# A change to a kernel

A Trainium2 kernel in Tile for eight cores. Each change is traced through the code before it is run; then its result is given, and at the end why.

## The inputs

From the reference program:

~~~python
kernel_name = 'mk_hybrid_d1_jaxref_r8_31123a'
~~~

The reference program's inputs, by name, type and shape, before any split over the cores:

~~~text
L0_attn_a_x: bfloat16 [8, 1024, 128]
L0_attn_a_Wqkv: bfloat16 [384, 128]
L0_attn_a_bqkv: bfloat16 [384]
L0_attn_a_gq: bfloat16 [128]
L0_attn_a_gk: bfloat16 [128]
L0_attn_a_Wout: bfloat16 [128, 128]
L0_attn_a_bout: bfloat16 [128]
L0_attn_a_gout: bfloat16 [128]
L0_attn_b_time_decay: bfloat16 [128]
L0_attn_b_time_first: bfloat16 [128]
L0_attn_b_time_mix_k: bfloat16 [1, 1, 128]
L0_attn_b_time_mix_v: bfloat16 [1, 1, 128]
L0_attn_b_time_mix_r: bfloat16 [1, 1, 128]
L0_attn_b_Wk: bfloat16 [128, 128]
L0_attn_b_Wv: bfloat16 [128, 128]
L0_attn_b_Wr: bfloat16 [128, 128]
L0_attn_b_Wo: bfloat16 [128, 128]
L0_ffn_Wr: bfloat16 [8, 128]
L0_ffn_br: bfloat16 [8]
L0_ffn_Wl1: bfloat16 [8, 128, 512]
L0_ffn_bl1: bfloat16 [8, 512]
L0_ffn_Wl2: bfloat16 [8, 256, 128]
L0_ffn_bl2: bfloat16 [8, 128]
L0_ffn_biases_N: bfloat16 [8]
~~~

## The kernel

This version passes the check below.

~~~python
import math
import numpy as np
import concourse.bass as bass
import concourse.tile as tile
from concourse import mybir
FP = mybir.dt.float32
BF = mybir.dt.bfloat16
HF = mybir.dt.float16
ALU = mybir.AluOpType
ACT = mybir.ActivationFunctionType
AX = mybir.AxisListType
PS = bass.MemoryType.PSUM
ET = mybir.EngineType
T = 1024
D = 128
CH = 256
NC = T // CH
NE = 8
LN_EPS = 1e-5
RMS_EPS = 1.1920929e-07
EPS_LIN = 1e-6
def input_shard_spec():
    return {"L0_attn_a_x": (("core_a", "core_b", "hbm"), None, None)}
def _tables():
    inv = 1.0 / 10000.0 ** (np.arange(0, 8, 2, dtype=np.float32) / 8.0)
    fr = np.outer(np.arange(T, dtype=np.float32), inv)
    cos8 = np.repeat(np.cos(fr), 2, axis=1)
    sin8 = np.repeat(np.sin(fr), 2, axis=1)
    sin8[:, 0::2] *= -1.0
    order = np.arange(T).reshape(NC, 128, 2).transpose(0, 2, 1).reshape(T)
    cos8, sin8 = cos8[order], sin8[order]
    cosT = np.tile(cos8.T, (16, 1))
    sinT = np.tile(sin8.T, (16, 1))
    tm = np.concatenate([cos8, sin8], axis=1).reshape(8, 128, 16).transpose(1, 0, 2).reshape(128, 128)
    ident = np.eye(128)
    bm = np.kron(np.eye(16), np.ones((8, 8)))
    early = np.concatenate([ident, tm], axis=1).astype(np.float16)
    late = np.concatenate([cosT, sinT, bm], axis=1).astype(np.float16)
    return early, late
def kernel(tc, ins, outs):
    nc = tc.nc
    g = {k[3:]: h[tuple(slice(None) for _ in h.shape)] for k, h in ins.items()}
    out = outs[0]
    early_np, late_np = _tables()
    c_early = nc.inline_tensor(early_np, name="earlyc")
    c_late = nc.inline_tensor(late_np, name="latec")
    from contextlib import ExitStack
    es = ExitStack()
    with es:
        cp = es.enter_context(tc.tile_pool(name="const", bufs=1))
        wp = es.enter_context(tc.tile_pool(name="work", bufs=2))
        pf = es.enter_context(tc.tile_pool(name="psumf", bufs=4, space=PS))
        pg = es.enter_context(tc.tile_pool(name="psumg", bufs=3, space=PS))
        py = es.enter_context(tc.tile_pool(name="psumy", bufs=1, space=PS))
        es.enter_context(tc.manual_schedule(engines={ET.Activation}))
        def psf(shape, name, dt=FP):
            return pf.tile(shape, dt, name=name, tag="f")
        def psg(shape, name, dt=FP):
            return pg.tile(shape, dt, name=name, tag="g")
        v, s, p, te, sy = nc.vector, nc.scalar, nc.gpsimd, nc.tensor, nc.sync
        def act(o, i, f, **kw):
            return s.activation(o, i, f, **kw)
        def tt(o, a, b, op, e=None):
            return (e or v).tensor_tensor(o, a, b, op)
        x_tm = cp.tile([128, 8, 128], BF, name="x_tm")
        xr = g["attn_a_x"][0].rearrange("(c p t) d -> p c (t d)", p=128, t=2)
        xv = x_tm[:].rearrange("p (c t) d -> p c (t d)", t=2)
        wq_n = cp.tile([128, 3, 128], BF, name="wq_n")
        early = cp.tile([128, 256], HF, name="early")
        gcol = cp.tile([128, 8], BF, name="gcol")
        bq_n = cp.tile([128, 3], BF, name="bq_n")
        late = cp.tile([128, 2 * T + 128], HF, name="late")
        sy.dma_start(xv[:, 0:2, :], xr[:, 0:2, :])
        s.dma_start(wq_n[:], g["attn_a_Wqkv"][:, :].rearrange("(j o) d -> o j d", o=128))
        sy.dma_start(early[:], c_early[:, :])
        s.dma_start(bq_n[:], g["attn_a_bqkv"].rearrange("(j o) -> o j", o=128))
        def col(e, j, vec):
            e.dma_start(gcol[:, j:j + 1], vec.rearrange("(p o) -> p o", o=1))
        col(s, 0, g["attn_a_gq"])
        col(sy, 1, g["attn_a_gk"])
        sy.dma_start(xv[:, 2:4, :], xr[:, 2:4, :])
        s.preload_act_table_set("natural_log_exp_and_others")
        sy.dma_start(late[:], c_late[:, :])
        wo_n = cp.tile([128, 128], BF, name="wo_n")
        brow = cp.tile([1, 2, 128], BF, name="brow")
        col(sy, 2, g["attn_a_gout"])
        sy.dma_start(wo_n[:], g["attn_a_Wout"][:, :])
        sy.dma_start(brow[:, 0, :], g["attn_a_bout"].rearrange("(o d) -> o d", o=1))
        sy.dma_start(brow[:, 1, :], g["attn_a_gout"].rearrange("(o d) -> o d", o=1))
        w1r = cp.tile([128, NE, 512], BF, name="w1r")
        w1b = cp.tile([128, NE, 512], BF, name="w1b")
        wl1 = g["ffn_Wl1"]
        for h in range(2):
            q = slice(4 * h, 4 * h + 4)
            sy.dma_start(w1r[:, q, :], wl1[q, :, :].rearrange("n d h -> d n h"))
            sy.dma_start(w1b[:, q, :], wl1[q, 127, :].partition_broadcast(128))
        wr_n = cp.tile([NE, 128], BF, name="wr_n")
        sy.dma_start(wr_n[:], g["ffn_Wr"][:, :])
        br_n = cp.tile([NE, 1], BF, name="br_n")
        sy.dma_start(br_n[:], g["ffn_br"].rearrange("(n o) -> n o", o=1))
        bN_bc = cp.tile([128, NE], BF, name="bN_bc")
        sy.dma_start(bN_bc[:], g["ffn_biases_N"].partition_broadcast(128))
        w2 = cp.tile([128, NE, 2, 128], BF, name="w2")
        sy.dma_start(w2[:], g["ffn_Wl2"][:, :, :].rearrange("n (k p) d -> p n k d", p=128))
        bl2 = cp.tile([NE, 128], BF, name="bl2")
        sy.dma_start(bl2[:], g["ffn_bl2"][:, :])
        wrk_n = cp.tile([128, 4, 128], BF, name="wrk_n")
        for j, nm in enumerate(("Wk", "Wv", "Wr", "Wo")):
            sy.dma_start(wrk_n[:, j, :], g["attn_b_" + nm][:, :])
        col(sy, 3, g["attn_b_time_decay"])
        col(sy, 4, g["attn_b_time_first"])
        col(sy, 5, g["attn_b_time_mix_k"][0, 0])
        col(sy, 6, g["attn_b_time_mix_v"][0, 0])
        col(sy, 7, g["attn_b_time_mix_r"][0, 0])
        identh = early[:, 0:128]
        tm = early[:, 128:256].rearrange("p (i e) -> p i e", e=16)
        cosT, sinT, bmask = late[:, 0:T], late[:, T:2 * T], late[:, 2 * T:]
        bc1 = cp.tile([128, 4], FP, name="bc1")
        for j, val in enumerate((LN_EPS, RMS_EPS, math.log(EPS_LIN), -0.5)):
            p.memset(bc1[:, j:j + 1], val)
        lneps, rmseps, lnel, nhalf = bc1[:, 0:1], bc1[:, 1:2], bc1[:, 2:3], bc1[:, 3:4]
        ones_r = cp.tile([1, 128], HF, name="ones_r")
        p.memset(ones_r[:], 1.0)
        mean_c = cp.tile([128, 1], HF, name="mean_c")
        p.memset(mean_c[:], 1.0 / 128.0)
        xsT = cp.tile([128, T + 1], HF, name="xsT")
        p.memset(xsT[:, 0:1], 0.0)
        PP = cp.tile([128, T + 1], FP, name="PPs")
        AA = cp.tile([128, T + 1], FP, name="AAs")
        BB = cp.tile([128, T + 1], FP, name="BBs")
        p.memset(PP[:, 0:1], -1e38)
        p.memset(AA[:, 0:1], 0.0)
        p.memset(BB[:, 0:1], 0.0)
        def rsqrt_act(o, i, scale, eps, n):
            t = wp.tile([128, n], FP, name="rst")
            act(t[:], i, ACT.Ln, scale=scale, bias=eps)
            act(o, t[:], ACT.Exp, scale=-0.5)
        def layernorm(xt, nt, ones, use_act, name):
            st = wp.tile([128, nt, 6], FP, name="bst" + name)
            mv = wp.tile([128, nt, 2], FP, name="bmv" + name)
            for t in range(nt):
                v.bn_stats(st[:, t, :], xt[:, t, :])
            for t in range(nt):
                v.bn_aggr(mv[:, t, :], st[:, t, :])
            rs = wp.tile([128, nt], FP, name="lrs" + name)
            if use_act:
                rsqrt_act(rs[:], mv[:, :, 1], 1.0, lneps, nt)
            else:
                ve = wp.tile([128, nt], FP, name="lve" + name)
                v.tensor_scalar(ve[:], mv[:, :, 1], LN_EPS, None, ALU.add)
                p.tensor_tensor(rs[:], ve[:], nhalf.to_broadcast([128, nt]), ALU.pow)
            xn = wp.tile([128, nt, 128], HF, name="xn" + name)
            w = 127 if ones else 128
            if ones:
                p.memset(xn[:, :, 127:128], 1.0)
            for t in range(nt):
                v.tensor_scalar(xn[:, t, 0:w], xt[:, t, 0:w], mv[:, t, 0:1], rs[:, t:t + 1], ALU.subtract, ALU.mult)
            return xn
        wq_m = cp.tile([128, 3, 128], HF, name="wq_m")
        tt(wq_m[:], wq_n[:], wq_n[:, :, 127:128].to_broadcast([128, 3, 128]), ALU.subtract)
        v.tensor_copy(wq_m[:, :, 127], bq_n[:])
        gcf = cp.tile([128, 8], FP, name="gcf")
        v.tensor_copy(gcf[:, 0:2], gcol[:, 0:2])
        wq_s = cp.tile([128, 2, 128], HF, name="wq_s")
        for j in range(2):
            v.tensor_scalar(wq_s[:, j, :], wq_m[:, j, :], gcf[:, j:j + 1], None, ALU.mult)
        wqT = cp.tile([128, 7, 128], HF, name="wqT")
        pw = psg([128, 5, 128], "pw", HF)
        for j in range(2):
            te.transpose(pw[:, j, :], wq_s[:, j, :], identh)
        for j in range(3):
            te.transpose(pw[:, 2 + j, :], wq_m[:, j, :], identh)
        pw4 = pw[:].rearrange("p j (i two) -> p j i two", two=2)
        wq4 = wqT[:].rearrange("p j (i two) -> p j i two", two=2)
        v.tensor_copy(wqT[:, 0:4:2, :], pw[:, 0:2, :])
        v.tensor_copy(wqT[:, 4:7, :], pw[:, 2:5, :])
        for h in range(2):
            act(wq4[:, 1:4:2, :, h], pw4[:, 0:2, :, 1 - h], ACT.Copy)
        qf = cp.tile([128, T], HF, name="qf")
        eps_row = cp.tile([1, T], HF, name="eps_row")
        psvk = py.tile([128, 129], FP, name="psvk", tag="y")
        xnA = [layernorm(x_tm[:, 4 * c:4 * c + 4, :], 4, True, True, "A") for c in range(2)]
        def attn1(c):
            cs = slice(c * 512, (c + 1) * 512)
            ts = slice(c * 4, (c + 1) * 4)
            pt = psg([128, 4, 128], "ptA", HF)
            for t in range(4):
                te.transpose(pt[:, t, :], xnA[c][:, t, :], identh)
            xT = wp.tile([128, 512], HF, name="xTa")
            act(xT[:], pt[:].rearrange("p a b -> p (a b)"), ACT.Copy)
            pku = psf([128, 4, 128], "pku")
            pk = psf([128, 4, 128], "pk")
            pkr = psf([128, 4, 128], "pkr")
            pv = psf([128, 4, 128], "pv")
            for o, j in ((pku, 5), (pk, 2), (pkr, 3), (pv, 6)):
                for t in range(4):
                    te.matmul(o[:, t, :], xT[:, t * 128:(t + 1) * 128], wqT[:, j, :], start=True, stop=True)
            pq = psg([128, 512], "pq")
            pqr = psg([128, 512], "pqr")
            pqu = psg([128, 512], "pqu")
            te.matmul(pqu[:], wqT[:, 4, :], xT[:], start=True, stop=True)
            te.matmul(pq[:], wqT[:, 0, :], xT[:], start=True, stop=True)
            te.matmul(pqr[:], wqT[:, 1, :], xT[:], start=True, stop=True)
            ssq = wp.tile([128, 4], FP, name="ssq")
            for t in range(4):
                junk = wp.tile([128, 128], BF, name="junk")
                act(junk[:], pku[:, t, :], ACT.Square, accum_out=ssq[:, t:t + 1])
            rk = wp.tile([128, 4], FP, name="rk")
            rsqrt_act(rk[:], ssq[:], 1.0 / 128.0, rmseps, 4)
            qsq = wp.tile([128, 512], HF, name="qsq")
            act(qsq[:], pqu[:], ACT.Square)
            k1 = wp.tile([128, 4, 128], HF, name="k1")
            k2 = wp.tile([128, 4, 128], HF, name="k2")
            for t in range(4):
                for o, i, e in ((k1, pk, 0), (k2, pkr, 8)):
                    tt(o[:, t, :].rearrange("p (h e) -> p h e", e=8), i[:, t, :].rearrange("p (h e) -> p h e", e=8),
                       tm[:, c * 4 + t:c * 4 + t + 1, e:e + 8].to_broadcast([128, 16, 8]), ALU.mult)
            kf = wp.tile([128, 4, 128], HF, name="kf")
            tt(k1[:], k1[:], k2[:], ALU.add)
            v.tensor_scalar(kf[:], k1[:], 0.0, None, ALU.max)
            vv = wp.tile([128, 4, 129], HF, name="vv")
            for t in range(4):
                act(vv[:, t, 0:128], pv[:, t, :], ACT.Copy, scale=rk[:, t:t + 1])
            v.tensor_copy(vv[:, :, 128], rk[:])
            for t in range(4):
                te.matmul(psvk[:], kf[:, t, :], vv[:, t, :], start=(c == 0 and t == 0), stop=(c == 1 and t == 3))
            q1 = wp.tile([128, 512], HF, name="q1")
            q2 = wp.tile([128, 512], HF, name="q2")
            tt(q1[:], pq[:], cosT[:, cs], ALU.mult)
            tt(q2[:], pqr[:], sinT[:, cs], ALU.mult)
            tt(q1[:], q1[:], q2[:], ALU.add)
            v.tensor_scalar(qf[:, cs], q1[:], 0.0, None, ALU.max)
            pms = psg([1, 512], "pms")
            te.matmul(pms[:], mean_c[:], qsq[:], start=True, stop=True)
            lnm = wp.tile([1, 512], FP, name="lnm")
            act(lnm[:], pms[:], ACT.Ln, bias=rmseps[0:1, :])
            act(eps_row[:, cs], lnm[:], ACT.Exp, scale=0.5, bias=lnel[0:1, :])
        attn1(0)
        attn1(1)
        v.tensor_copy(gcf[:, 2:3], gcol[:, 2:3])
        wo2 = cp.tile([128, 2, 128], HF, name="wo2")
        v.tensor_scalar(wo2[:, 1, :], wo_n[:], gcf[:, 2:3], None, ALU.mult)
        v.tensor_copy(wo2[:, 0, :], wo_n[:])
        pw = psg([128, 2, 128], "pwo", HF)
        te.transpose(pw[:, 0, :], wo2[:, 0, :], identh)
        te.transpose(pw[:, 1, :], wo2[:, 1, :], identh)
        woT = cp.tile([128, 2, 128], HF, name="woT")
        v.tensor_copy(woT[:], pw[:])
        brow2 = cp.tile([1, 2, 128], HF, name="brow2")
        v.tensor_copy(brow2[:, 0, :], brow[:, 0, :])
        v.tensor_mul(brow2[:, 1, :], brow[:, 0, :], brow[:, 1, :])
        wr_m = cp.tile([NE, 128], FP, name="wr_m")
        v.tensor_scalar(wr_m[:], wr_n[:], wr_n[:, 127:128], None, ALU.subtract)
        v.tensor_copy(wr_m[:, 127:128], br_n[:])
        identf = cp.tile([NE, NE], FP, name="identf")
        v.tensor_copy(identf[:], identh[0:NE, 0:NE])
        pwr = psg([128, NE], "pwr")
        te.transpose(pwr[:], wr_m[:], identf[:])
        wrT = cp.tile([128, 2, NE], HF, name="wrT")
        v.tensor_copy(wrT[:, 0, :], pwr[:])
        tt(wrT[:, 1, :], pwr[:], wrT[:, 0, :], ALU.subtract)
        Mb = cp.tile([128, 128], BF, name="Mb")
        Db = cp.tile([128, 128], BF, name="Db")
        ks = cp.tile([128, 1], FP, name="ks")
        tt(Mb[:], psvk[:, 0:128], bmask, ALU.mult)
        v.tensor_copy(ks[:], psvk[:, 128:129])
        v.tensor_scalar(Db[:], bmask, ks[:], None, ALU.mult)
        x1 = cp.tile([128, 8, 128], FP, name="x1")
        x2 = cp.tile([128, 8, 128], FP, name="x2")
        x3 = cp.tile([128, 8, 128], FP, name="x3")
        def attn2(c):
            cs = slice(c * 512, (c + 1) * 512)
            pN = psf([128, 512], "pN")
            pD = psf([128, 512], "pD")
            te.matmul(pD[:], Db[:], qf[:, cs], start=True, stop=False)
            te.matmul(pD[:], ones_r[:], eps_row[:, cs], start=False, stop=True)
            te.matmul(pN[:], Mb[:], qf[:, cs], start=True, stop=True)
            lnd = wp.tile([128, 512], FP, name="lnd")
            act(lnd[:], pD[:], ACT.Ln)
            rd = wp.tile([128, 512], FP, name="rd")
            act(rd[:], lnd[:], ACT.Exp, scale=-1.0)
            aT = wp.tile([128, 512], HF, name="aT")
            tt(aT[:], pN[:], rd[:], ALU.mult)
            po = psg([128, 4, 128], "po")
            pog = psg([128, 4, 128], "pog")
            for t in range(4):
                lt = aT[:, t * 128:(t + 1) * 128]
                te.matmul(po[:, t, :], lt, woT[:, 0, :], start=True, stop=False)
                te.matmul(po[:, t, :], ones_r[:], brow2[:, 0, :], start=False, stop=True)
                te.matmul(pog[:, t, :], lt, woT[:, 1, :], start=True, stop=False)
                te.matmul(pog[:, t, :], ones_r[:], brow2[:, 1, :], start=False, stop=True)
            ssq = wp.tile([128, 4], FP, name="ssq")
            for t in range(4):
                junk = wp.tile([128, 128], BF, name="junk")
                act(junk[:], po[:, t, :], ACT.Square, accum_out=ssq[:, t:t + 1])
            ro = wp.tile([128, 4], FP, name="ro")
            rsqrt_act(ro[:], ssq[:], 1.0 / 128.0, rmseps, 4)
            for t in range(4):
                i = c * 4 + t
                v.scalar_tensor_tensor(x1[:, i, :], pog[:, t, :], ro[:, t:t + 1], x_tm[:, i, :], ALU.mult, ALU.add)
        ew_dram = nc.dram_tensor("ew_dram", [8, NE, CH], HF)
        fstate = {}
        def ffn_pre(xin, c, idx, use_act=False):
            xt = xin[:, 2 * c:2 * c + 2, :]
            xn = layernorm(xt, 2, True, use_act, "F")
            yield
            pt = psg([128, 2, 128], "ptF", HF)
            for t in range(2):
                te.transpose(pt[:, t, :], xn[:, t, :], identh)
            xT = wp.tile([128, CH], HF, name="xTf", bufs=3)
            act(xT[:], pt[:].rearrange("p a b -> p (a b)"), ACT.Copy)
            yield
            psS = psg([128, 2, NE], "psS")
            for t in range(2):
                for h in range(2):
                    te.matmul(psS[:, t, :], xT[:, t * 128:(t + 1) * 128], wrT[:, h, :], start=(h == 0), stop=(h == 1))
            sh = [128, 2, NE]
            bc = lambda a: a.rearrange("p (t o) -> p t o", o=1).to_broadcast(sh)
            sel = wp.tile(sh, FP, name="sel")
            m8 = wp.tile(sh, FP, name="m8")
            ew = wp.tile(sh, HF, name="ew")
            tt(sel[:], psS[:], bN_bc[:].rearrange("p (o n) -> p o n", o=1).to_broadcast(sh), ALU.add)
            for t in range(2):
                v.max(m8[:, t, :], sel[:, t, :])
            yield
            mk = wp.tile(sh, FP, name="mk")
            ms = wp.tile(sh, FP, name="ms")
            S = wp.tile([128, 2], FP, name="Ssum")
            for t in range(2):
                v.tensor_scalar(mk[:, t, :], sel[:, t, :], m8[:, t, 1:2], 0.5, ALU.is_ge, ALU.mult)
            tt(ms[:], psS[:], mk[:], ALU.mult)
            v.tensor_reduce(S[:], ms[:], AX.X, ALU.add)
            d = wp.tile(sh, FP, name="dsc")
            tt(d[:], psS[:], bc(S[:]), ALU.subtract)
            yield
            if use_act:
                tt(d[:], d[:], mk[:], ALU.mult)
                act(d[:], d[:], ACT.Exp, scale=-4.0)
                v.tensor_scalar(d[:], d[:], 1.0, None, ALU.add)
                v.reciprocal(d[:], d[:])
                v.scalar_tensor_tensor(ew[:], d[:], 2.0, mk[:], ALU.mult, ALU.mult)
            else:
                act(d[:], d[:], ACT.Tanh)
                v.scalar_tensor_tensor(ew[:], d[:], 1.0, mk[:], ALU.add, ALU.mult)
            yield
            pe = psg([NE, 2, 128], "pe", HF)
            for t in range(2):
                te.transpose(pe[:, t, :], ew[:, t, :], identh)
            ewT = wp.tile([NE, CH], HF, name="ewT", bufs=3)
            v.tensor_copy(ewT[:], pe[:].rearrange("p a b -> p (a b)"))
            ewb = wp.tile([128, NE, CH], HF, name="ewb", bufs=3)
            sy.dma_start(ew_dram[idx], ewT[:])
            sy.dma_start(ewb[:], ew_dram[idx].partition_broadcast(128))
            yield
            xs = wp.tile([128, NE, CH], HF, name="xs", bufs=3)
            xb = lambda n: xT[:].rearrange("p (o k) -> p o k", o=1).to_broadcast([128, n, CH])
            tt(xs[:, 0:2, :], ewb[:, 0:2, :], xb(2), ALU.mult)
            for n in range(2, NE, 2):
                tt(xs[:, n:n + 2, :], ewb[:, n:n + 2, :], xb(2), ALU.mult, p)
            fstate[idx] = (xT, ewT, xs)
            yield
        def ffn_main(xin, dst, c, idx):
            xT, ewT, xs = fstate.pop(idx)
            psy = py.tile([128, 2, 128], FP, name="psy", tag="y")
            def second(n, hh):
                if n == 0:
                    for t in range(2):
                        te.matmul(psy[:, t, :], ewT[:, t * 128:(t + 1) * 128], bl2[:], start=(t == 0), stop=False)
                for hb in range(2):
                    for t in range(2):
                        te.matmul(psy[:, t, :], hh[:, hb, t * 128:(t + 1) * 128], w2[:, n, hb, :], start=False,
                                  stop=(n == NE - 1 and hb == 1 and t == 1))
            prev = None
            for n in range(NE):
                pa = psf([128, 2, CH], "pa")
                pb = psf([128, 2, CH], "pb")
                for hb in range(2):
                    te.matmul(pa[:, hb, :], w1[:, n, hb * 128:(hb + 1) * 128], xT[:], start=True, stop=True)
                for hb in range(2):
                    te.matmul(pb[:, hb, :], w1[:, n, 256 + hb * 128:256 + (hb + 1) * 128], xs[:, n, :], start=True, stop=True)
                if prev is not None:
                    second(n - 1, prev)
                sa = wp.tile([128, 2, CH], HF, name="sa", bufs=3)
                act(sa[:], pa[:], ACT.Silu)
                hh = wp.tile([128, 2, CH], BF, name="hh", bufs=3)
                tt(hh[:], pb[:], sa[:], ALU.mult)
                prev = hh
                yield
            second(NE - 1, prev)
            tt(dst[:, 2 * c:2 * c + 2, :], psy[:], xin[:, 2 * c:2 * c + 2, :], ALU.add)
        rstate = {}
        def rwkv_head(c):
            o = c * CH
            xn = layernorm(x2[:, 2 * c:2 * c + 2, :], 2, False, False, "R")
            yield
            pt = psg([128, 2, 128], "ptR", HF)
            for t in range(2):
                te.transpose(pt[:, t, :], xn[:, t, :], identh)
            act(xsT[:, 1 + o:1 + o + CH].rearrange("d (p t) -> d t p", t=2), pt[:], ACT.Copy)
            yield
            prv = psg([128, 2, CH], "prv")
            pk = psg([128, CH], "pkR")
            for q, j in ((pk[:], 0), (prv[:, 0, :], 2), (prv[:, 1, :], 1)):
                te.matmul(q, wrkT[:, 2 * j, :], xsT[:, 1 + o:1 + o + CH], start=True, stop=False)
                te.matmul(q, wrkT[:, 2 * j + 1, :], xsT[:, o:o + CH], start=False, stop=True)
            tr = wp.tile([128, CH], HF, name="trR")
            vh = wp.tile([128, CH], HF, name="vhR")
            act(tr[:], prv[:, 0, :], ACT.Tanh, scale=0.5)
            act(vh[:], prv[:, 1, :], ACT.Copy)
            yield
            v.tensor_tensor_scan(PP[:, 1 + o:1 + o + CH], wdec[:].to_broadcast([128, CH]), pk[:], PP[:, o:o + 1], ALU.add, ALU.max)
            z = wp.tile([128, CH], FP, name="zR")
            tt(z[:], PP[:, o:o + CH], pk[:], ALU.subtract)
            yield
            A = wp.tile([128, 2, CH], FP, name="argA")
            B = wp.tile([128, 2, CH], FP, name="argB")
            v.tensor_scalar(A[:, 0, :], z[:], wdec[:], 0.0, ALU.add, ALU.min)
            v.tensor_scalar(B[:, 0, :], z[:], wdec[:], 0.0, ALU.add, ALU.max)
            p.tensor_scalar(A[:, 1, :], z[:], negu[:], 0.0, ALU.add, ALU.min)
            p.tensor_scalar(B[:, 1, :], z[:], negu[:], 0.0, ALU.add, ALU.max)
            rstate[c] = (A, B, tr, vh)
            yield
        def rwkv_exp(c):
            A, B, tr, vh = rstate[c]
            E1 = wp.tile([128, 2, CH], HF, name="E1")
            E2 = wp.tile([128, 2, CH], HF, name="E2")
            act(E1[:], A[:], ACT.Exp)
            act(E2[:], B[:], ACT.Exp, scale=-1.0)
            rstate[c] = (E1, E2, tr, vh)
        def rwkv_mid(c):
            o = c * CH
            cur, prev = slice(1 + o, 1 + o + CH), slice(o, o + CH)
            E1, E2, tr, vh = rstate[c]
            kv = wp.tile([128, 2, CH], HF, name="kvR")
            tt(kv[:], E2[:], vh[:].rearrange("p (o k) -> p o k", o=1).to_broadcast([128, 2, CH]), ALU.mult)
            v.tensor_tensor_scan(BB[:, cur], E1[:, 0, :], E2[:, 0, :], BB[:, o:o + 1], ALU.mult, ALU.add)
            yield
            v.tensor_tensor_scan(AA[:, cur], E1[:, 0, :], kv[:, 0, :], AA[:, o:o + 1], ALU.mult, ALU.add)
            yield
            d = wp.tile([128, CH], FP, name="dR")
            num = wp.tile([128, CH], FP, name="numR")
            tt(d[:], E1[:, 1, :], BB[:, prev], ALU.mult, p)
            tt(num[:], E1[:, 1, :], AA[:, prev], ALU.mult, p)
            yield
            tt(d[:], d[:], E2[:, 1, :], ALU.add)
            tt(num[:], num[:], kv[:, 1, :], ALU.add)
            yield
            v.scalar_tensor_tensor(num[:], tr[:], 1.0, num[:], ALU.add, ALU.mult)
            rstate[c] = (d, num)
            yield
        def rwkv_tail(c):
            d, num = rstate[c]
            act(d[:], d[:], ACT.Ln, scale=2.0)
            ri = wp.tile([128, CH], FP, name="riR")
            act(ri[:], d[:], ACT.Exp, scale=-1.0)
            rstate[c] = (ri, num)
        def rwkv_fin(c):
            ri, num = rstate.pop(c)
            yT = wp.tile([128, CH], HF, name="yTR")
            tt(yT[:], num[:], ri[:], ALU.mult)
            po = psg([128, 2, 128], "poR")
            yv = yT[:].rearrange("d (p t) -> d t p", t=2)
            for t in range(2):
                te.matmul(po[:, t, :], yv[:, t, :], wrkT[:, 6, :], start=True, stop=True)
            tt(x3[:, 2 * c:2 * c + 2, :], po[:], x2[:, 2 * c:2 * c + 2, :], ALU.add)
            yield
        def run(gen):
            for _ in gen:
                pass
        def chain(*gs):
            for q in gs:
                yield from q
        attn2(0)
        run(ffn_pre(x1, 0, 0, True))
        attn2(1)
        w1 = cp.tile([128, NE, 512], HF, name="w1")
        for n in range(NE):
            tt(w1[:, n, :], w1r[:, n, :], w1b[:, n, :], ALU.subtract, p)
        p.dma_start(w1[127:128, :, :], g["ffn_bl1"][:, :].rearrange("(o n) h -> o n h", o=1))
        wdec = cp.tile([128, 1], FP, name="wdec")
        negu = cp.tile([128, 1], FP, name="negu")
        v.tensor_copy(gcf[:, 3:8], gcol[:, 3:8])
        act(wdec[:], gcf[:, 3:4], ACT.Exp)
        v.tensor_scalar(wdec[:], wdec[:], -1.0, None, ALU.mult)
        v.tensor_scalar(negu[:], gcf[:, 4:5], -1.0, None, ALU.mult)
        omm = cp.tile([128, 3], FP, name="omm")
        v.tensor_scalar(omm[:], gcf[:, 5:8], -1.0, 1.0, ALU.mult, ALU.add)
        wrkT = cp.tile([128, 7, 128], HF, name="wrkT")
        def rwkv_weights():
            wrk_h = cp.tile([128, 4, 128], HF, name="wrk_h")
            p.tensor_copy(wrk_h[:], wrk_n[:])
            pw = psg([128, 4, 128], "pwR", HF)
            for j in range(4):
                te.transpose(pw[:, j, :], wrk_h[:, j, :], identh)
            yield
            for j in range(3):
                v.tensor_scalar(wrkT[:, 2 * j, :], pw[:, j, :], gcf[:, 5 + j:6 + j], None, ALU.mult)
                v.tensor_scalar(wrkT[:, 2 * j + 1, :], pw[:, j, :], omm[:, j:j + 1], None, ALU.mult)
                yield
            v.tensor_copy(wrkT[:, 6, :], pw[:, 3, :])
            yield
        mine = [cp.tile([128, 2, 128], BF, name=f"mine{c}") for c in range(NC)]
        every = [cp.tile([128, 8, 256], BF, name=f"every{c}") for c in range(NC)]
        outv = out.rearrange("r (c p t) d -> c p r (t d)", p=128, t=2)
        def slot(j, bg, visit):
            xin, dst, c = (x1, x2, j) if j < NC else (x3, None, j - NC)
            if dst is None:
                f = ffn_main2(xin, mine[c], c, j)
            else:
                f = ffn_main(xin, dst, c, j)
            steps = list_steps(bg)
            k = 0
            for _ in f:
                for _ in range(3):
                    next(steps, None)
            for _ in steps:
                pass
            for q in visit:
                q()
        def list_steps(bg):
            return chain(*bg)
        class _View:
            def __init__(self, t, c):
                self.t, self.c = t, c
            def __getitem__(self, k):
                return self.t[:]
        def ffn_main2(xin, m, c, idx):
            return ffn_main(xin, _View(m, c), c, idx)
        slot(0, [ffn_pre(x1, 1, 1), rwkv_weights()], [])
        slot(1, [rwkv_head(0), ffn_pre(x1, 2, 2)], [lambda: rwkv_exp(0)])
        slot(2, [ffn_pre(x1, 3, 3), rwkv_mid(0), rwkv_head(1)], [lambda: rwkv_tail(0), lambda: rwkv_exp(1)])
        slot(3, [rwkv_fin(0), ffn_pre(x3, 0, 4), rwkv_mid(1), rwkv_head(2)],
             [lambda: rwkv_tail(1), lambda: rwkv_exp(2)])
        with tc.collective(replica_groups=[list(range(8))], shared_outs=[e[:] for e in every], sems=NC) as cc:
            def send(c):
                cc.remote_dma_broadcast_einops(every[c][:], mine[c][:].rearrange("p t d -> p (t d)"),
                                               remote_sem=cc.sems[c], repeat="R p f -> S p R f")
                cc.wait_inc(cc.sems[c], 16, acquire=[every[c][:]])
            def store(c):
                for h in range(2):
                    (sy, s)[h].dma_start(outv[c][:, 4 * h:4 * h + 4, :], every[c][:, 4 * h:4 * h + 4, :])
            slot(4, [rwkv_fin(1), ffn_pre(x3, 1, 5), rwkv_mid(2), rwkv_head(3)],
                 [lambda: rwkv_tail(2), lambda: rwkv_exp(3)])
            send(0)
            slot(5, [rwkv_fin(2), ffn_pre(x3, 2, 6), rwkv_mid(3)], [lambda: rwkv_tail(3)])
            send(1)
            slot(6, [rwkv_fin(3), ffn_pre(x3, 3, 7)], [])
            send(2)
            slot(7, [], [])
            send(3)
        for c in range(NC):
            store(c)
~~~

## The check

Each version is built for the chip and then run in the instruction-level simulator with its race detector on. The run must end, and the outputs must be finite and agree with the reference within bounds. A version can fail by a data race, a semaphore race, a deadlock, NaN or inf, wrong values, a read of memory that it has not written, or a refusal by the build. The simulator fills memory that was never written with NaN and refuses most reads of bytes that still belong to an earlier tile. Tile gives a tile its slot at its first write; tiles of one tag take their slots in the order in which the code first writes them, while other ready work may be reordered; a deadlock over slots is found when the kernel is built. The race detector takes semaphore waits and drains, with what follows from them, as order. Queue order serves between TensorE's matmuls and transposes, except in the row-tile case below; on another engine it does not order a compute instruction's write after an earlier compute instruction's read, whatever the distance. It also counts as data races, when nothing orders them, two engines on one PSUM bank and 32-partition quadrant, reads included; two matmuls from different row tiles of one tiling mode into one bank and quadrant; and two Pool instructions in which different Q7 cores both read or both write the same 16 partitions, the cores being counted from each operand's start partition. A wait on an engine's compute instruction covers its earlier compute instructions. Most reads of SBUF or PSUM bytes last written under another tensor's name are refused, padding included.

## Change 1, to the kernel above

~~~diff
--- before.py
+++ after.py
@@ -52,14 +52,23 @@
         pf = es.enter_context(tc.tile_pool(name="psumf", bufs=4, space=PS))
         pg = es.enter_context(tc.tile_pool(name="psumg", bufs=3, space=PS))
         py = es.enter_context(tc.tile_pool(name="psumy", bufs=1, space=PS))
-        es.enter_context(tc.manual_schedule(engines={ET.Activation}))
         def psf(shape, name, dt=FP):
             return pf.tile(shape, dt, name=name, tag="f")
         def psg(shape, name, dt=FP):
             return pg.tile(shape, dt, name=name, tag="g")
         v, s, p, te, sy = nc.vector, nc.scalar, nc.gpsimd, nc.tensor, nc.sync
+        groups = [["N", [], []]]
+        order_info = mybir.DependencyInfo(mybir.DependencyClass.NoSync, mybir.DependencyReason.DATA)
         def act(o, i, f, **kw):
-            return s.activation(o, i, f, **kw)
+            ins_ = s.activation(o, i, f, **kw)
+            cls = "S" if f in (ACT.Silu, ACT.Tanh) else "N" if f in (ACT.Exp, ACT.Ln) else None
+            if cls:
+                if groups[0][0] != cls:
+                    groups[0] = [cls, [], groups[0][1]]
+                groups[0][1].append(ins_.ins)
+                for q in groups[0][2]:
+                    tc.add_manual_dep(ins_.ins, q.name, order_info, reason="table set order")
+            return ins_
         def tt(o, a, b, op, e=None):
             return (e or v).tensor_tensor(o, a, b, op)
         x_tm = cp.tile([128, 8, 128], BF, name="x_tm")
@@ -279,6 +288,7 @@
             act(lnd[:], pD[:], ACT.Ln)
             rd = wp.tile([128, 512], FP, name="rd")
             act(rd[:], lnd[:], ACT.Exp, scale=-1.0)
+            yield
             aT = wp.tile([128, 512], HF, name="aT")
             tt(aT[:], pN[:], rd[:], ALU.mult)
             po = psg([128, 4, 128], "po")
@@ -289,12 +299,14 @@
                 te.matmul(po[:, t, :], ones_r[:], brow2[:, 0, :], start=False, stop=True)
                 te.matmul(pog[:, t, :], lt, woT[:, 1, :], start=True, stop=False)
                 te.matmul(pog[:, t, :], ones_r[:], brow2[:, 1, :], start=False, stop=True)
+            yield
             ssq = wp.tile([128, 4], FP, name="ssq")
             for t in range(4):
                 junk = wp.tile([128, 128], BF, name="junk")
                 act(junk[:], po[:, t, :], ACT.Square, accum_out=ssq[:, t:t + 1])
             ro = wp.tile([128, 4], FP, name="ro")
             rsqrt_act(ro[:], ssq[:], 1.0 / 128.0, rmseps, 4)
+            yield
             for t in range(4):
                 i = c * 4 + t
                 v.scalar_tensor_tensor(x1[:, i, :], pog[:, t, :], ro[:, t:t + 1], x_tm[:, i, :], ALU.mult, ALU.add)
@@ -470,9 +482,9 @@
         def chain(*gs):
             for q in gs:
                 yield from q
-        attn2(0)
+        for _ in zip(attn2(0), attn2(1)):
+            pass
         run(ffn_pre(x1, 0, 0, True))
-        attn2(1)
         w1 = cp.tile([128, NE, 512], HF, name="w1")
         for n in range(NE):
             tt(w1[:, n, :], w1r[:, n, :], w1b[:, n, :], ALU.subtract, p)
~~~

### Trace

1. The diff, hunk by hunk.
   - Hunk 1 drops `manual_schedule(engines={ET.Activation})`. `act` now files each Exp/Ln ("N") and each Silu/Tanh ("S") in a group, and adds a NoSync edge from each instruction to every member of the previous group.
   - Hunk 2 turns `attn2` into a generator with a `yield` after the `rd` activation. The tiles are pN and pD (tag "f", 4 slots), and lnd and rd.
   - Hunk 3 adds a `yield` after the po/pog matmuls (tag "g", 3 slots) and another after `rsqrt_act(ro[:], ...)`. The loop that writes `x1[:, i, :]` follows the third one.
   - Hunk 4 replaces `attn2(0)` and `attn2(1)` by `for _ in zip(attn2(0), attn2(1)): pass`, and moves `run(ffn_pre(x1, 0, 0, True))` after both.

2. Grouping edges. At the start `groups[0]` is `["N", [], []]`. Every Ln/Exp of attn1, attn2, the first `ffn_pre` and `wdec` joins this N group with an empty predecessor list. The first Silu of `slot(0, ...)` makes `["S", [], <all N so far>]`, and that Silu and its group mates get an edge to each of them. `rwkv_exp(0)` after slot 1 opens the next N group behind all the S members. Each `q` was traced before `ins_`. Does an edge close a cycle? With the first argument as the dependent instruction, each edge points to earlier traced work. It orders fewer ACT pairs than full program order would. The argument sense is not printed beyond the call, so nothing rests on it. The edges are NoSync and carry no data; semaphores for real dependencies still come from the access history. Square and Copy join no group, so they are free to move within their data dependencies and the slot order of the tags they write.

3. Tag "f" under the interleave. First writes run pD0, pN0, pD1, pN1, which is four tiles for `bufs=4`. They follow pku/pk/pkr/pv of attn1(1), whose readers are that call's own Square, multiplies and scaled Copies, none of which needs an attn2 tile. pD0 is released by `act(lnd[:], pD[:], ACT.Ln)` and pN0 by the aT multiply. The first pa and pb of slot 0 come later. This closes.

4. Tag "g" under the interleave. Round 2 writes po0, pog0, po1, pog1: four tiles on `bufs=3`. Is this a slot deadlock? pog1 needs a slot, and the earliest release is po0, whose last readers are the four `act(junk[:], po[:, t, :], ACT.Square, ...)` traced in round 3 of the first generator. Those depend on the po0 matmuls (already placed), on `junk` (2 slots, released as each Square ends) and on ssq (2 slots, earlier holders being the attn1 pair). None depends on pog1. On TensorE, pog1's first matmul waits, but po0's matmuls precede it. ACT is a different engine and can run the Squares while TensorE waits. pog0 itself needs ro0, which comes from ssq0 by Ln/Exp in the first N group, with no predecessors. No cycle: the slot count costs time only.

5. lnd, rd, aT, ssq, ro and rst are in `wp` with `bufs=2`, and the pair of generators holds at most two of each. The two rst tiles are each consumed by the Exp right after. po and pog each take 128 × 4 × 4 B = 2 KiB per partition, one bank. The bank total is 4+3+1 = 8, unchanged. This closes.

6. Now the `zip` loop by hand. The body of `attn2` has three yields, giving four sections: A (to rd), B (aT, matmuls), C (Square, ro), D (the `scalar_tensor_tensor` loop).
   - Trip 1: next on generator 0 runs A0; next on generator 1 runs A1.
   - Trip 2: B0, then B1.
   - Trip 3: C0, then C1. Both are now suspended at the third `yield`.
   - Trip 4: next on generator 0 resumes after the third `yield`, runs D0 for i = 0..3, then returns, raising StopIteration.
   What does `zip` do at that point? It ends as soon as the first iterator is exhausted and does not call next on the second. Generator 1 remains suspended before D1; when discarded it is closed at that `yield`, and the code after it does not execute.

7. What D1 would have written: with c = 1, `i = c * 4 + t` gives 4..7, so `v.scalar_tensor_tensor(x1[:, i, :], pog[:, t, :], ...)` for x1[:, 4:8, :]. Is there another writer of those bytes? `x1 = cp.tile([128, 8, 128], FP, name="x1")` has no memset, and the printed code only reads x1 elsewhere: `slot` passes it as `xin` to `ffn_main`, whose destination is `x2`, and `ffn_pre` takes it as input. So x1[:, 4:8, :] (2 KiB of each partition's 4 KiB) is not written under any name.

8. Who reads it? `run(ffn_pre(x1, 0, 0, True))` reads x1[:, 0:2, :], and `ffn_pre(x1, 1, 1)` reads 2:4; both were written by D0. `slot(1, [rwkv_head(0), ffn_pre(x1, 2, 2)], ...)` reads `xin[:, 2 * c:2 * c + 2, :]` with c = 2, that is x1[:, 4:6, :], in `v.bn_stats(st[:, t, :], xt[:, t, :])`. Slot 2 does the same for 6:8 with c = 3. `ffn_main` for c = 2 and 3 also adds `xin[:, 2 * c:2 * c + 2, :]` to psy. The x1 tile has its slot from the write of i = 0, so the allocation exists; only those bytes lack a write.

9. Would the build stop before the run? pog1 and ro1 are written and left without readers, so their release depends only on their writes, which lets ptF take a slot sooner. A dropped reader adds no wait. No operand in the changed lines is of a new kind: same engines, same memories, same shapes.

10. Races from freeing ACT: tracked accesses are still ordered by the access history, and PSUM bank pairs are serialised within a tensor. po1 and pog1 are separate tiles in separate banks. The Trainium skill has two engines on one bank and quadrant collide; pog1 reuses po0's bank only after po0's release. No race arises.

11. Weighing. The slot pressure on tag "g" resolves, and the table grouping adds only backward order. The missing section D1 is certain on every schedule: the first VectorE `bn_stats` on x1[:, 4, :] reads bytes that nothing wrote. The simulator holds NaN there, so if the read were not stopped, NaN would pass through mean and variance into x2, x3 and the output. The nearer description is the read of unwritten memory itself; NaN on the way is the alternative face of the same fault. The forecast is failure by a read of never-written x1.

Verdict before the run: it reads memory that it has not written, or goes out of bounds (chance of passing: 3 in 100).

### Result

The version read memory that it had not written, or went out of bounds.

~~~text
concourse.bass_interp.WorkerFailure: Worker process crashed during simulation: 1 (exit code 1), 2 (exit code 1), 3 (exit code 1), 4 (exit code 1), 5 (exit code 1), 6 (exit code 1), 7 (exit code 1), 8 (exit code 1)
Worker 1 raised RuntimeError: Attempt to read data for sbuf tensor x1_427 (id: 86) accessed memory that's uninitialized
(The other workers' errors are in this exception's `raised`, and on stderr.)
~~~

## Trying a fix

Steps 6 to 8 found this fault: `zip` stops when `attn2(0)` ends, so `attn2(1)` never runs past its third `yield`. The message names `x1_427` as uninitialized, which is x1, whose blocks 4 to 7 stay unwritten until `ffn_pre(x1, 2, 2)` and `ffn_pre(x1, 3, 3)` read them.

~~~diff
--- before.py
+++ after.py
@@ -311,4 +311,5 @@
                 i = c * 4 + t
                 v.scalar_tensor_tensor(x1[:, i, :], pog[:, t, :], ro[:, t:t + 1], x_tm[:, i, :], ALU.mult, ALU.add)
+            yield
         ew_dram = nc.dram_tensor("ew_dram", [8, NE, CH], HF)
         fstate = {}
~~~

A fourth `yield` after the x1 loop lets trip 4 of `zip` run the last section of both generators, so all eight blocks of x1 are written. The new risk is in what the first fault hid: `pog` of the second half now has readers, with four tiles of tag "g" on three slots, and a freed ScalarE order under the NoSync edges. Po0 can be released before pog1 is needed, so no cycle over slots is seen. Chance of passing: 77 in 100.

The patched version passed the check.

The pass confirms that the added `yield` cures the fault: `attn2(1)` now receives its fourth `next` and emits its writes. The patched version was not run on a chip. Grouping and interleave are kept, and no order is added between instructions. The call could be mended instead, by a loop that drains both generators; as patched, the loop still relies on both having equally many yields and on no code standing after the last one.

## Why change 1 failed

The deciding rule is Python's `zip`, applied to the code: it ends at the first exhausted iterator and does not resume the later one. The uninitialized-read refusal comes from the message. Before the change, `attn2` was a plain function, so each call emitted its whole body.

A chip would be harmed too: half of `x1` would hold whatever SBUF held before, and it feeds the second half of the tokens (512 to 1023), through `x2` and `x3`, into the output (not run).

The trace in hindsight. The forecast was right. Step 6 decided it by running the `zip` loop to the fourth trip; steps 7 and 8 found the absent writer and the first reader, and these steps hold.

Step 2 left the sense of `add_manual_dep`'s arguments open. The patched version keeps `act` and its edges and passed, so for this check they close no cycle and bring no race. The same pass bears out step 4: four "g" tiles on three slots do not deadlock there, now with `pog1` read as well. It found no race of the kind step 10 weighed.

To carry over. When straight-line kernel code becomes generators advanced together by `zip`, count the `next` calls each one receives: once one generator ends, whatever code the others have left is not traced.
